# A change to a kernel

A Trainium2 kernel in raw Bass. Each change is traced through the code before it is run; then its result is given, and at the end why.

## The inputs

The reference program's inputs, by name, type and shape:

~~~text
x: float32 [16, 112, 256]
ctx_1024: float32 [16, 375, 256]
L0_attn_Wq: float32 [256, 256]
L0_attn_bq: float32 [256]
L0_attn_Wk: float32 [256, 256]
L0_attn_bk: float32 [256]
L0_attn_Wv: float32 [256, 256]
L0_attn_bv: float32 [256]
L0_attn_Wo: float32 [256, 256]
L0_attn_bo: float32 [256]
L0_attn_relpos_table: float32 [128, 256]
L0_attn_ln_gamma: float32 [256]
L0_attn_ln_beta: float32 [256]
L0_attn_Wrk: float32 [256, 256]
L0_attn_brk: float32 [256]
L0_attn_Wrq: float32 [256, 256]
L0_attn_brq: float32 [256]
L0_xattn_Wq: float32 [256, 256]
L0_xattn_Wk: float32 [256, 256]
L0_xattn_Wv: float32 [256, 256]
L0_xattn_gru_wih: float32 [768, 256]
L0_xattn_gru_whh: float32 [768, 256]
L0_xattn_gru_bih: float32 [768]
L0_xattn_gru_bhh: float32 [768]
L0_xattn_slot_norm_w: float32 [256]
L0_xattn_input_norm_w: float32 [256]
L0_ffn_w_gate: float32 [704, 256]
L0_ffn_w_up: float32 [704, 256]
L0_ffn_w_down: float32 [256, 704]
~~~

## The kernel

This version passes the check below. Parts that the changes do not touch are left out, as marked.

~~~python
from contextlib import ExitStack
import concourse.bass as bass
from concourse import mybir
F32 = mybir.dt.float32
I32 = mybir.dt.int32
ALU = mybir.AluOpType
ACT = mybir.ActivationFunctionType
AX = mybir.AxisListType
P = 128
B, S, D = 16, 112, 256
NH, HD, WIN = 16, 16, 128
M_CTX = 375
# ... lines 13 to 36 left out
def after(eng, sem, count):
    if not (isinstance(count, int) and count <= 0):
        eng.wait_ge(sem, count)
def wait_apart(eng, settled, sem, count):
    if isinstance(count, int):
        after(eng, sem, count)
    else:
        count = eng.to_reg(count)
        eng.wait_ge(*settled)
        eng.wait_ge(sem, count)
def steps(eng, n, body, head=1, tail=0):
    for i in range(head):
        body(i)
    with eng.Fori(head, n - tail) as i:
        body(i)
    for i in range(n - tail, n):
        body(i)
def by_pairs(eng, step):
    for b in range(6):
        step(b, b % 2)
    with eng.Fori(3, B // 2 - 2) as n:
        step(2 * n, 0)
        step(2 * n + 1, 1)
    for b in range(B - 4, B):
        step(b, b % 2)
def exists(b):
    return not isinstance(b, int) or 0 <= b < B
# ... lines 64 to 82 left out
def quantise(eng, q, src, done, count, i, before=None):
    if i:
        eng.wait_ge(before or done, count)
# ... lines 86 to 124 left out
def project(nc, a, ident, qk_T, v_tok, rel_T, head_mask, q_scr):
    PAIR = 2 * S
    NP = B // 2
    with ExitStack() as ctx:
# ... lines 129 to 154 left out
        s_x = [sem(f"x_in_{i}") for i in range(2)]
# ... lines 156 to 172 left out
        def _(sp):
            def load(i, slot):
                sp.dma_start(x_in[:, slot], a["x"][bass.ds(2 * i, 2)].rearrange("b s d -> s b d")).then_inc(s_x[slot], 16)
# ... lines 176 to 181 left out
            def two(n):
                for u in range(2):
                    sp.wait_ge(s_tr, 2 * n + u + 1)
                    load(2 * n + u + 2, u)
                    store(2 * n + u)
            steps(sp, NP // 2 - 1, two)
# ... lines 188 to 210 left out
        def _(act):
# ... lines 212 to 233 left out
            def pairs(n):
                for u in range(2):
                    i = 2 * n + u
                    act.wait_ge(s_tr, i + 1)
                    after(act, s_mm, i - 1)
                    act.copy(x_T[:, u].rearrange("p k b s -> p (k b s)"), tr_ps[:, u, 0:2 * PAIR]).then_inc(s_te, 1)
            steps(act, NP // 2, pairs)
        @block.tensor
        def _(pe):
# ... lines 243 to 260 left out
            def turn(i, u, count):
                pe.wait_ge(s_x[u], 16 * count)
                after(pe, s_te, i - 1)
# ... lines 264 to 268 left out
            def multiply(i, u):
                pe.wait_ge(s_te, i + 1)
                after(pe, s_qke, i)
# ... lines 272 to 275 left out
                after(pe, s_ve, i)
# ... lines 277 to 281 left out
            def pairs(n, last=False):
                turn(2 * n + 1, 1, n + 1)
                multiply(2 * n, 0)
                if not last:
# ... lines 286 to 288 left out
            with pe.Fori(1, NP // 2 - 1) as n:
                pairs(n)
            pairs(NP // 2 - 1, last=True)
        @block.vector
        def _(dve):
# ... lines 294 to 319 left out
            steps(dve, NP, pairs)
def attend(nc, ident, qk_T, v_tok, rel_T, head_mask, q_scr, o_tok):
# ... lines 322 to 324 left out
    with ExitStack() as ctx:
# ... lines 326 to 365 left out
        def _(dve):
            def spreads(half, base, which):
                src = qk_T[:, 2 * which:2 * which + 2].rearrange("p f (b t) -> p f b t", b=B)[:, half]
                for c in range(NC):
                    g = base + c
                    after(dve, s_rm, g - 3)
# ... lines 372 to 375 left out
            def add(t, b, u):
                dve.wait_ge(s_log, t + 1)
                after(dve, s_pt, t - 1)
# ... lines 379 to 385 left out
            def neg_max(t, u):
                dve.wait_ge(s_max, t + 1)
                after(dve, s_exp, t - 1)
                dve.tensor_scalar(neg_top[:, u], top[:, u], -scale, None, ALU.mult).then_inc(s_neg, 1)
            def norm(t, b, half, u):
                dve.wait_ge(s_pv, t + 1)
                after(dve, s_o, t - 1)
# ... lines 393 to 397 left out
            def half_(half):
# ... lines 399 to 409 left out
                def two(n, last=False):
                    t = t0 + 2 * n
                    logits(t + 3, 2 * n + 3, 1)
                    norm(t, 2 * n, half, 0)
                    if not last:
                        logits(t + 4, 2 * n + 4, 0)
                    norm(t + 1, 2 * n + 1, half, 1)
                steps(dve, NT // 2 - 2, two)
                two(NT // 2 - 2, last=True)
# ... lines 419 to 423 left out
        def _(act):
# ... lines 425 to 434 left out
            def evac(t, u):
                act.wait_ge(s_pt, t + 1)
                after(act, s_pv, t - 1)
                act.copy(prob_T[:, u].rearrange("s (k h) j -> s k (h j)", k=2), pt_ps[0:S, :, 0:4 * S]).then_inc(s_pte, 1)
            for half in range(2):
# ... lines 440 to 447 left out
                def two(n):
                    for u in range(2):
                        evac(t0 + 2 * n + u, u)
                        expo(t0 + 2 * n + 2 + u, u)
                steps(act, NT // 2 - 1, two)
# ... lines 453 to 455 left out
        def _(pool):
# ... lines 457 to 459 left out
            def stage(t, b, u):
                wait_apart(pool, (s_one, 2 * HH), s_log, t - 1)
                pool.tensor_copy(lhs[0:S, u], c2p[:, :, bass.ds(b * HH, HH)].rearrange("s i h -> s h i")).then_inc(s_stage, 1)
            for half in range(2):
# ... lines 464 to 470 left out
                def two(n):
                    for u in range(2):
                        stage(t0 + 2 * n + u, 2 * n + u, u)
                steps(pool, NT // 2, two)
        @block.sync
        def _(sp):
            def rows(t, b, half, u):
                after(sp, s_log, t - 1)
# ... lines 479 to 481 left out
            for half in range(2):
                def two(n):
                    for u in range(2):
                        rows(half * NT + 2 * n + u, 2 * n + u, half, u)
                steps(sp, NT // 2, two)
        @block.tensor
        def _(pe):
            def relative(base, which, half):
                for c in range(NC):
                    g = base + c
                    pe.wait_ge(s_sp, g + 1)
                    after(pe, s_re, g - 3)
# ... lines 494 to 499 left out
            def logits(t, u, count):
                pe.wait_ge(s_stage, t + 1)
                pe.wait_ge(s_rows[u], 32 * count)
                after(pe, s_add, t - 1)
# ... lines 504 to 507 left out
            def turn(t, u):
                pe.wait_ge(s_exp, t + 1)
                after(pe, s_pte, t)
# ... lines 511 to 513 left out
            def values(t, b, half, u):
                pe.wait_ge(s_pte, t + 1)
                after(pe, s_o, t - 1)
# ... lines 517 to 520 left out
            for half in range(2):
# ... lines 522 to 533 left out
                def two(n, last=False):
                    turn(t0 + 2 * n + 1, 1)
                    logits(t0 + 2 * n + 3, 1, half0 + n + 2)
                    values(t0 + 2 * n, 2 * n, half, 0)
                    turn(t0 + 2 * n + 2, 0)
                    if not last:
                        logits(t0 + 2 * n + 4, 0, half0 + n + 3)
                    values(t0 + 2 * n + 1, 2 * n + 1, half, 1)
                steps(pe, NT // 2 - 2, two)
                two(NT // 2 - 2, last=True)
# ... lines 544 to 557 left out
def join_and_fold(nc, a, ident, x_tok, x_T, w):
    NG = 6
    with ExitStack() as ctx:
        def sb(name, shape, dt=F32):
            return ctx.enter_context(nc.sbuf_tensor(name, shape, dt))
        def ps(name, shape):
            return ctx.enter_context(nc.psum_tensor(name, shape, F32))
        def sem(name):
            return ctx.enter_context(nc.semaphore(name))
        wo = sb("wo", [P, KT, D])
        bo = sb("bo_row", [S, D])
        wih = sb("wih", [P, NG, D])
        whh = sb("whh", [P, NG, D])
        wq = sb("slot_wq", [P, KT, D])
        wk = sb("slot_wk", [P, KT, D])
        wv = sb("slot_wv", [P, KT, D])
        wih_T = sb("wih_T", [P, KT, 3 * D])
        slot_w = sb("slot_w", [P, KT])
        in_w = sb("in_w", [P, KT])
        in_row = sb("in_row", [P, D])
        bih = sb("bih", [P, NG])
        bhh = sb("bhh", [P, NG])
        neg_half = sb("neg_half", [S, 1])
        x_in = sb("x_again", [S, 2, D])
        o_st = sb("o_staged", [S, 2, D])
        o_T = sb("o_T", [P, 2, KT, S])
        y = sb("y", [S, 2, D])
        y_n = sb("y_normed", [S, 2, D])
        st = sb("y_stats", [S, 2, 6])
        mv = sb("y_mean_var", [S, 2, 2])
        rs = sb("y_rstd", [S, 2, 1])
        f_ps = ps("f_ps", [P, 3, 512])
        ot_ps = ps("ot_ps", [P, 512])
        y_ps = ps("y_ps", [P, 2, 512])
        yt_ps = ps("yt_ps", [P, 512])
        banks = (f_ps[:, 0:2], y_ps)
        s_w = sem("join_weights_in")
        s_tw = sem("gate_and_score_weights_in")
        s_fw = sem("fold_weights_in")
        s_rw = sem("row_weights_in")
        s_f = sem("fold_multiplied")
        s_fs = sem("scores_folded")
        s_fe = sem("fold_evacuated")
        s_fb = sem("fold_biases")
        s_c = sem("join_constants")
        s_x = [sem(f"x_again_in_{i}") for i in range(2)]
        s_st = sem("o_staged_done")
        s_ot = sem("o_transposed")
        s_ote = sem("o_T_ready")
        s_y = sem("wo_multiplied")
        s_xb = sem("x_plus_bo")
        s_ya = sem("y_added")
        s_bn = sem("y_stats_done")
        s_mv = sem("y_mean_var_done")
        s_rs = sem("y_rstd_done")
        s_var = sem("y_var_eps")
        s_yn = sem("y_normed_ready")
        s_cp = sem("x_tok_written")
        s_yt = sem("y_transposed")
        s_yte = sem("x_T_written")
        block = ctx.enter_context(nc.Block())
        @block.sync
        def _(sp):
            def load(b, u):
                sp.dma_start(x_in[:, u], a["x"][b]).then_inc(s_x[u], 16)
            sp.dma_start(wih[:, :, :], a["xgru_wih"].rearrange("(k p) n -> p k n", p=P)).then_inc(s_tw, 16)
            sp.dma_start(wq[:, :, :], a["xWq"].rearrange("(k p) n -> p k n", p=P)).then_inc(s_tw, 16)
            for t, v in ((slot_w[:, :], a["xslot_norm_w"]), (in_row[:, :], row(a["in_row"], P))):
                sp.dma_start(t, v).then_inc(s_rw, 16)
            load(0, 0)
            load(1, 1)
            sp.dma_start(wo[:, :, :], a["Wo"].rearrange("(k p) n -> p k n", p=P)).then_inc(s_w, 16)
            sp.dma_start(bo[:, :], row(a["bo"], S)).then_inc(s_w, 16)
            with sp.Fori(0, B // 2 - 1) as n:
                for u in range(2):
                    sp.wait_ge(s_ya, 2 * n + u + 1)
                    load(2 * n + u + 2, u)
        @block.gpsimd
        def _(pool):
            pool.memset(neg_half[:, :], -0.5).then_inc(s_c, 1)
            pool.memset(w.ones[:, :], 1.0).then_inc(s_c, 1)
            pool.wait_ge(s_c, 1)
            def power(b, u):
                pool.wait_ge(s_var, b + 1)
                pool.tensor_tensor(rs[:, u], rs[:, u], neg_half[:, :], ALU.pow).then_inc(s_rs, 1)
# ... lines 643 to 657 stand in the diff
            act.dma_start(wk[:, :, :], a["xWk"].rearrange("(k p) n -> p k n", p=P)).then_inc(s_tw, 16)
            act.dma_start(wv[:, :, :], a["xWv"].rearrange("(k p) n -> p k n", p=P)).then_inc(s_fw, 16)
            act.dma_start(in_w[:, :], a["xinput_norm_w"]).then_inc(s_fw, 16)
            act.dma_start(bih[:, :], a["xgru_bih"]).then_inc(s_fw, 16)
            act.dma_start(bhh[:, :], a["xgru_bhh"]).then_inc(s_fw, 16)
            for k in range(KT):
                for i, dst in enumerate((wih_T, w.gh)):
                    act.wait_ge(s_f, 2 * k + i + 1)
                    act.copy(dst[:, k].rearrange("p (n m) -> p n m", n=2), banks[i][:, :, 0:3 * P]).then_inc(s_fe, 1)
            act.wait_ge(s_fw, 4 * 16)
            for k in range(KT):
                act.wait_ge(s_f, 5 + k)
                act.activation(w.gx[:, k].rearrange("p (n m) -> p n m", n=2), banks[k][:, :, 0:3 * P], ACT.Copy,
                               scale=in_w[:, k:k + 1]).then_inc(s_fe, 1)
            def stage(b, u):
                wait_apart(act, (s_fw, 4 * 16), s_ot, b - 1)
                act.copy(o_st[:, u], x_tok[:, b]).then_inc(s_st, 1)
            def one(b, u):
                act.wait_ge(s_ot, b + 1)
                after(act, s_y, b - 1)
                act.copy(o_T[:, u].rearrange("p k s -> p (k s)"), ot_ps[:, 0:KT * S]).then_inc(s_ote, 1)
# ... lines 679 to 701 stand in the diff
            dve.wait_ge(s_fw, 4 * 16)
            dve.tensor_tensor(w.b_rz[:, :], bih[:, 0:4], bhh[:, 0:4], ALU.add).then_inc(s_fb, 1)
            dve.tensor_scalar(w.b_hn[:, :], bhh[:, 4:6], 0.5, None, ALU.mult).then_inc(s_fb, 1)
            dve.tensor_copy(w.b_in[:, :], bih[:, 4:6]).then_inc(s_fb, 1)
            dve.wait_ge(s_fb, 1)
            dve.tensor_scalar(w.b_rz[:, :], w.b_rz[:, :], 0.5, None, ALU.mult).then_inc(s_fb, 1)
            dve.wait_ge(s_rw, 32)
            dve.wait_ge(s_fs, 1)
            for k in range(KT):
# ... lines 711 to 722 stand in the diff
                wait_apart(dve, (s_w, 32), s_bn, b + 1)
                dve.bn_aggr(mv[:, u], st[:, u]).then_inc(s_mv, 1)
                dve.wait_ge(s_mv, b + 1)
                dve.tensor_scalar(rs[:, u], mv[:, u, 1:2], LN_EPS, None, ALU.add).then_inc(s_var, 1)
            def finish(b, u):
                dve.wait_ge(s_rs, b + 1)
# ... lines 729 to 748 stand in the diff
            for k in range(KT):
                for i, src in enumerate((wih, whh)):
                    after(pe, s_fe, 2 * k + i - 1)
                    for j in range(NG):
                        mm = pe.transpose(banks[i][:, j // 3, (j % 3) * P:(j % 3 + 1) * P], src[:, j, k * P:(k + 1) * P], ident[:, :])
                    mm.then_inc(s_f, 1)
                if k == 0:
                    for kq in range(KT):
                        for e in range(KT):
                            mm = pe.matmul(f_ps[:, 2, kq * D:(kq + 1) * D], wq[:, e, kq * P:(kq + 1) * P], wk[:, e, :],
                                           start=(e == 0), stop=(e == KT - 1))
                    mm.then_inc(s_fs, 1)
            pe.wait_ge(s_fw, 4 * 16)
            for k in range(KT):
                pe.wait_ge(s_fe, 3 + k)
                for n in range(2):
                    for e in range(KT):
                        mm = pe.matmul(banks[k][:, n, 0:3 * P], wv[:, e, k * P:(k + 1) * P], wih_T[:, e, n * 3 * P:(n + 1) * 3 * P],
                                       start=(e == 0), stop=(e == KT - 1))
                mm.then_inc(s_f, 1)
            pe.wait_ge(s_w, 32)
            def turn_o(b, u):
                pe.wait_ge(s_st, b + 1)
                after(pe, s_ote, b)
                for k in range(KT):
                    mm = pe.transpose(ot_ps[:, k * S:(k + 1) * S], o_st[:, u, k * P:(k + 1) * P], ident[0:S, 0:S])
                mm.then_inc(s_ot, 1)
            def project_o(b, u):
                pe.wait_ge(s_ote, b + 1)
                after(pe, s_ya, b - 1)
                for k in range(KT):
                    mm = pe.matmul(y_ps[0:S, u, 0:D], o_T[:, u, k], wo[:, k], start=(k == 0), stop=(k == KT - 1))
                mm.then_inc(s_y, 1)
            def turn_y(b, u):
                pe.wait_ge(s_yn, b + 1)
                after(pe, s_yte, b)
                for k in range(KT):
# ... lines 786 to 807 stand in the diff
    G = B // GB
    GT = GB * S
    MT, MP = 3, M_CTX // 3
    CH = GB
    R = 3
    RMS_EPS = 1e-6
    with ExitStack() as ctx:
        def sb(name, shape, dt=F32):
            return ctx.enter_context(nc.sbuf_tensor(name, shape, dt))
        def ps(name, shape):
            return ctx.enter_context(nc.psum_tensor(name, shape, F32))
        def sem(name):
            return ctx.enter_context(nc.semaphore(name))
        cn = sb("ctx_rows", [MP, 2, GB * MT, D])
        c_T = sb("ctx_T", [P, 2, KT, GB * MT * MP])
        junk = sb("ctx_squares", [MP, CH, D])
        ssq = sb("ctx_ssq", [MP, 2, CH])
        rstd = sb("ctx_rstd", [MP, 2, CH])
        nhalf = sb("neg_halves", [MP, CH])
        eps = sb("sqrt_eps", [P, 1])
        sq = sb("h_squared", [P, KT, GT])
        rt = sb("h_rms", [P, GT])
        rsb = sb("h_scale", [P, GT])
        q_T = sb("slot_q_T", [P, KT, GT])
        ss = sb("scores", [MP, 2, MT, S])
        mx = sb("score_max", [MP, 2, MT])
        nmx = sb("score_neg_max", [MP, 2, MT])
        ex = sb("score_exp", [MP, 2, MT, S])
        sm = sb("score_sum", [MP, 2, MT])
        rsm = sb("score_rsum", [MP, 2, MT])
        at = sb("slot_attn", [MP, 2, MT, S])
        cs = sb("attn_colsum", [P, 2, S])
        up = sb("slot_update", [P, KT, GB, S])
        hn = sb("gate_hn", [P, KT, GT])
        tr = sb("gate_r", [P, KT, GT])
        tn = sb("gate_n", [P, KT, GT])
        tz = sb("gate_z", [P, KT, GT])
        dh = sb("h_minus_n", [P, KT, GT])
        q_gu = Quant(sb, "q_gu", WR, 2 * D)
        q_dn = Quant(sb, "q_dn", P, I_FF // 2)
        gate = ps("gate_ps", [P, 4, 512])
        sc = ps("score_ps", [P, 2, 512])
        u_ps = ps("update_ps", [P, 2, 512])
        s_ctx = [sem(f"ctx_in_{i}") for i in range(2)]
        s_k = sem("rounds_constants")
        s_w = sem("ffn_weights_in")
        s_qw = sem("weight_quant_chain")
        s_csq = sem("ctx_squared")
        s_cvar = sem("ctx_var")
        s_crs = sem("ctx_rstd_ready")
        s_cn = sem("ctx_normed")
        s_ct = sem("ctx_transposed")
        s_cte = sem("ctx_T_ready")
        s_sq = sem("h_squared_ready")
        s_ss = sem("h_ssq_multiplied")
        s_rt = sem("h_rms_ready")
        s_rs = sem("h_scale_ready")
        s_q = sem("q_multiplied")
        s_qe = sem("q_T_ready")
        s_hn = sem("hn_multiplied")
        s_hne = sem("hn_ready")
        s_sc = sem("scores_multiplied")
        s_ssc = sem("scores_scaled")
        s_mx = sem("score_max_ready")
        s_nm = sem("score_neg_max_ready")
        s_ex = sem("score_exp_ready")
        s_rsm = sem("score_rsum_ready")
        s_at = sem("attn_ready")
        s_up = sem("update_multiplied")
        s_c1 = sem("colsum_eps")
        s_c2 = sem("colsum_inverse")
        s_upe = sem("update_ready")
        s_r = sem("r_multiplied")
        s_re = sem("r_ready")
        s_xn = sem("xn_multiplied")
        s_rh = sem("r_hn_ready")
        s_xne = sem("n_sum_ready")
        s_n = sem("n_ready")
        s_d = sem("h_minus_n_ready")
        s_z = sem("z_multiplied")
# ... lines 888 to 891 left out
        def all_rounds(eng, one):
            with eng.Fori(0, G // 2) as gg:
                for c in range(2 * R):
                    one(6 * gg + c, 2 * gg + c // R, c // R, c % R)
# ... lines 896 to 899 left out
        def _(sp):
# ... lines 901 to 906 left out
            with sp.Fori(0, G // 2) as gg:
# ... lines 908 to 929 left out
        def _(act):
            def chunk(n, v, k, u, count):
                act.wait_ge(s_ctx[v], 16 * count)
                after(act, s_crs, n - 1)
# ... lines 934 to 947 left out
            def one(rd, g, v, r):
                h = h_of(g)
                wait_apart(act, (s_k, 2), s_h, 2 * rd + KT)
                act.activation(sq[:, :, :], h, ACT.Square).then_inc(s_sq, 1)
                act.wait_ge(s_q, rd + 1)
                act.copy(q_T[:, :, :], gate[:, 1:3, 0:GT]).then_inc(s_qe, 1)
                act.wait_ge(s_ss, rd + 1)
                act.activation(rt[:, :], sc[:, 1, 0:GT], ACT.Sqrt, bias=eps[:, :]).then_inc(s_rt, 1)
                for k in range(KT):
                    act.wait_ge(s_hn, 2 * rd + k + 1)
                    act.activation(hn[:, k], gate[:, 3 if k == 0 else 0, 0:GT], ACT.Identity, scale=0.5,
                                   bias=w.b_hn[:, k:k + 1]).then_inc(s_hne, 1)
                for b in range(GB):
                    act.wait_ge(s_nm, GB * rd + b + 1)
                    for j in range(MT):
                        ins = act.activation(ex[:, b % 2, j], ss[:, b % 2, j], ACT.Exp,
                                             bias=nmx[:, b % 2, j:j + 1], accum_out=sm[:, b % 2, j:j + 1])
                    ins.then_inc(s_ex, 1)
                for k in range(KT):
                    act.wait_ge(s_r, 2 * rd + k + 1)
                    act.activation(tr[:, k], gate[:, 1 + k, 0:GT], ACT.Tanh, scale=0.5, bias=w.b_rz[:, k:k + 1]).then_inc(s_re, 1)
                chunk(rd + 3, 1 - v, r, (3 * v + r + 1) % 2, loads(v))
                for k in range(KT):
                    act.wait_ge(s_xne, 2 * rd + k + 1)
                    act.activation(tn[:, k], tn[:, k], ACT.Tanh, bias=w.b_in[:, k:k + 1]).then_inc(s_n, 1)
                for k in range(KT):
                    act.wait_ge(s_z, 2 * rd + k + 1)
                    act.activation(tz[:, k], sc[:, k, 0:GT], ACT.Tanh, scale=0.5,
                                   bias=w.b_rz[:, 2 + k:3 + k]).then_inc(s_ze, 1)
                turned(rd + 3, 1 - v, r)
            with act.Fori(0, G // 2) as gg:
                def loads(v):
                    return gg + 1 + v
                for c in range(2 * R):
                    one(6 * gg + c, 2 * gg + c // R, c // R, c % R)
        @block.vector
        def _(dve):
# ... lines 985 to 994 left out
            def one(rd, g, v, r, gg):
# ... lines 996 to 1056 left out
            with dve.Fori(0, G // 2) as gg:
                for c in range(2 * R):
                    one(6 * gg + c, 2 * gg + c // R, c // R, c % R, gg)
        @block.tensor
        def _(pe):
# ... lines 1062 to 1069 left out
            for k in range(R):
                after(pe, s_cte, 2 * k)
# ... lines 1072 to 1077 left out
            def one(rd, g, v, r):
# ... lines 1079 to 1138 left out
            all_rounds(pe, one)
def feed_forward(nc, ident, x_tok, x_T, w_gu, w_dn, out):
# ... lines 1141 to 1145 left out
    with ExitStack() as ctx:
# ... lines 1147 to 1208 left out
        def _(sp):
            def two(n):
                for u in range(2):
                    b = 2 * n + u
                    sp.wait_ge(s_o, b + 1)
                    sp.dma_start(out[b], o_st[:, u]).then_inc(s_out[u], 16)
            with sp.Fori(0, B // 2) as n:
                two(n)
# ... lines 1217 to 1219 left out
        def _(pool):
# ... lines 1221 to 1228 left out
            def scale_x(b, u):
# ... lines 1230 to 1232 left out
                after(pool, s_tx, b - 1)
                pool.tensor_tensor(blocks(xq[:, u]), blocks(qx[u].y[:, :]), over(qx[u].scale, S, qx[u].nb), ALU.mult).then_inc(s_xq, 1)
            def scale_h(b, u):
                quantise(pool, qh[u], None, s_ph, H_STEPS * (b + 1), H_STEPS, before=s_qh)
                pool.wait_ge(s_ph, b + 1)
                after(pool, s_th, b - 1)
# ... lines 1239 to 1243 left out
            def step(b, u):
                if exists(b + 2):
                    scale_x(b + 2, u)
                if exists(b + 3):
                    pow2(b + 3, 1 - u)
                if exists(b - 2):
                    pow3(b - 2, u)
                scale_h(b, u)
            by_pairs(pool, step)
# ... lines 1253 to 1255 left out
        def _(act):
            def stage(b, u):
                wait_apart(act, (s_c, 1), s_ts, b - 1)
                act.copy(st[:, u], x_T[:, :, bass.ds(b * S, S)]).then_inc(s_st, 1)
            def xq_out(b, u):
                act.wait_ge(s_tx, b + 1)
                after(act, s_gu, b - 1)
                act.copy(xq_T[:, u].rearrange("p k s -> p (k s)"), xq_ps[:, 0:KT * S]).then_inc(s_xe, 1)
            def silu(b, u):
                act.wait_ge(s_gu, b + 1)
                after(act, s_hh, b - 1)
                act.activation(sg[:, u, 0:512], gu_ps[0:S, 0, :], ACT.Silu)
                act.activation(sg[:, u, 512:I_FF], gu_ps[0:S, 1, 0:I_FF - 512], ACT.Silu).then_inc(s_sg, 1)
            def hq_out(b, u):
                act.wait_ge(s_th, b + 1)
                after(act, s_dn, b - 1)
# ... lines 1272 to 1274 left out
            stage(0, 0)
            stage(1, 1)
# ... lines 1277 to 1288 left out
            stage(2, 0)
            def step(b, u):
                silu(b, u)
                if exists(b + 1):
                    xq_out(b + 1, 1 - u)
                if exists(b + 3):
                    stage(b + 3, 1 - u)
                if exists(b - 2):
                    hq_out(b - 2, u)
            by_pairs(act, step)
# ... lines 1299 to 1301 left out
        def _(dve):
            def start(i, b, u, s_in, y, sums, s_y, stat, mv, rs, s_v):
                if i == 0:
                    dve.wait_ge(s_in, b + 1)
                    dve.tensor_tensor(y[:, u], sums[0:S, 0:D], x_tok[:, b], ALU.add).then_inc(s_y, 1)
                elif i == 1:
                    dve.wait_ge(s_y, 3 * b + 1)
                    dve.bn_stats(stat[:, u], y[:, u]).then_inc(s_y, 1)
                elif i == 2:
                    wait_apart(dve, (s_ts, 1), s_y, 3 * b + 2)
                    dve.bn_aggr(mv[:, u], stat[:, u]).then_inc(s_y, 1)
                else:
                    dve.wait_ge(s_y, 3 * b + 3)
                    dve.tensor_scalar(rs[:, u], mv[:, u, 1:2], LN_EPS, None, ALU.add).then_inc(s_v, 1)
# ... lines 1316 to 1319 left out
            def end2(b, u):
# ... lines 1321 to 1323 left out
                after(dve, s_xq, b - 1)
# ... lines 1325 to 1330 left out
            def quant_h(i, b, u):
                if i == 0:
                    dve.wait_ge(s_hh, b + 1)
                    after(dve, s_hq, b - 1)
                quantise(dve, qh[u], hh[:, u], s_qh, H_STEPS * b + i, i)
            def end3(b, u):
                dve.wait_ge(s_p3, b + 1)
                if isinstance(b, int):
                    after(dve, s_out[u], 16 * (b // 2))
# ... lines 1340 to 1350 left out
            def step(b, u):
                hidden(b, u)
                if exists(b + 2):
                    end2(b + 2, u)
                if exists(b - 3):
                    end3(b - 3, 1 - u)
                for i in range(QK):
                    if i < H_STEPS:
                        quant_h(i, b, u)
                    if exists(b + 2) and i < X_STEPS:
                        quant_x(i, b + 2, u)
                for i in range(4):
                    if exists(b + 3):
                        start2(i, b + 3, 1 - u)
                    if exists(b - 2):
                        start3(i, b - 2, u)
            by_pairs(dve, step)
# ... lines 1368 to 1373 left out
        def _(pe):
            def turn_s(b, u):
                pe.wait_ge(s_st, b + 1)
                if isinstance(b, int) and b < 2:
                    after(pe, s_y2, b)
# ... lines 1379 to 1383 left out
            def turn_x(b, u):
                pe.wait_ge(s_xq, b + 1)
                pe.wait_ge(s_y2, 3 * min(b + 1, B - 1) + 1 if isinstance(b, int) else 3 * b + 4)
# ... lines 1387 to 1389 left out
            def gate_up(b, u):
                pe.wait_ge(s_xe, b + 1)
                after(pe, s_hh, b)
# ... lines 1393 to 1396 left out
            def turn_h(b, u):
                pe.wait_ge(s_hq, b + 1)
                after(pe, s_he, b)
# ... lines 1400 to 1403 left out
            def down(b, u):
                pe.wait_ge(s_he, b + 1)
                after(pe, s_y3, 3 * (b - 2) + 1 if exists(b - 2) else 0)
# ... lines 1407 to 1411 left out
            for i in range(2):
                for k in range(KT):
                    for half in range(2):
                        n = (i * KT + k) * 2 + half
                        after(pe, s_we, n - 1)
# ... lines 1417 to 1429 left out
            def step(b, u):
                if exists(b + 2):
                    turn_s(b + 2, u)
                if exists(b - 3):
                    down(b - 3, 1 - u)
                gate_up(b, u)
                if exists(b + 1):
                    turn_x(b + 1, 1 - u)
                if exists(b - 2):
                    turn_h(b - 2, u)
            by_pairs(pe, step)
# ... lines 1441 to 1470 left out
~~~

## The check

Each version is built for the chip and then run in the instruction-level simulator with its race detector on. The run must end, and the outputs must be finite and agree with the reference within bounds. A version can fail by a data race, a semaphore race, a deadlock, NaN or inf, wrong values, a read of memory that it has not written, or a refusal by the build. The simulator fills memory that was never written with NaN and refuses most reads of bytes that still belong to an earlier tile. The race detector takes semaphore waits and drains, with what follows from them, as order. Queue order serves between TensorE's matmuls and transposes, except in the row-tile case below; on another engine it does not order a compute instruction's write after an earlier compute instruction's read, whatever the distance. It also counts as data races, when nothing orders them, two engines on one PSUM bank and 32-partition quadrant, reads included; two matmuls from different row tiles of one tiling mode into one bank and quadrant; and two Pool instructions in which different Q7 cores both read or both write the same 16 partitions, the cores being counted from each operand's start partition. A wait on an engine's compute instruction covers its earlier compute instructions. Most reads of SBUF or PSUM bytes last written under another tensor's name are refused, padding included.

## Change 1, to the kernel above

~~~diff
--- before.py
+++ after.py
@@ -643,15 +643,12 @@
             def write(b, u):
                 wait_apart(pool, (s_c, 2), s_yn, b + 1)
                 pool.tensor_copy(x_tok[:, b], y_n[:, u]).then_inc(s_cp, 1)
-            power(0, 0)
-            def two(n, last=False):
-                power(2 * n + 1, 1)
-                write(2 * n, 0)
-                if not last:
-                    power(2 * n + 2, 0)
-                write(2 * n + 1, 1)
-            steps(pool, B // 2 - 1, two)
-            two(B // 2 - 1, last=True)
+            def step(b, u):
+                power(b, u)
+                if exists(b - 1):
+                    write(b - 1, 1 - u)
+            by_pairs(pool, step)
+            write(B - 1, 1)
         @block.scalar
         def _(act):
             act.dma_start(whh[:, :, :], a["xgru_whh"].rearrange("(k p) n -> p k n", p=P)).then_inc(s_tw, 16)
@@ -679,23 +676,19 @@
             def back(b):
                 wait_apart(act, (s_fw, 4 * 16), s_yt, b + 1)
                 act.copy(x_T[:, :, bass.ds(b * S, S)], yt_ps[:, 0:KT * S].rearrange("p (k s) -> p k s", k=KT)).then_inc(s_yte, 1)
-            stage(0, 0)
-            stage(1, 1)
-            one(0, 0)
-            def two(n, last=False):
-                if not last:
-                    stage(2 * n + 2, 0)
-                one(2 * n + 1, 1)
-                if not isinstance(n, int) or n:
-                    back(2 * n - 1)
-                if not last:
-                    stage(2 * n + 3, 1)
-                    one(2 * n + 2, 0)
-                back(2 * n)
-            two(0)
-            with act.Fori(1, B // 2 - 1) as n:
-                two(n)
-            two(B // 2 - 1, last=True)
+            for b in range(3):
+                stage(b, b % 2)
+                if b < 2:
+                    one(b, b)
+            def step(b, u):
+                if exists(b + 3):
+                    stage(b + 3, 1 - u)
+                if exists(b + 2):
+                    one(b + 2, u)
+                if exists(b - 2):
+                    back(b - 2)
+            by_pairs(act, step)
+            back(B - 2)
             back(B - 1)
         @block.vector
         def _(dve):
@@ -711,12 +704,13 @@
                 dve.scalar_tensor_tensor(out=w.scores[:, k], in0=f_ps[:, 2, k * D:(k + 1) * D], scalar=slot_w[:, k:k + 1],
                                          in1=in_row[:, :], op0=ALU.mult, op1=ALU.mult).then_inc(s_fb, 1)
             dve.wait_ge(s_w, 32)
-            def xb(b, u, count):
-                dve.wait_ge(s_x[u], 16 * count)
+            def xb(b, u):
+                dve.wait_ge(s_x[u], 8 * (b - u) + 16)
                 dve.tensor_tensor(x_in[:, u], x_in[:, u], bo[:, :], ALU.add).then_inc(s_xb, 1)
             def start(b, u):
                 dve.wait_ge(s_xb, b + 1)
                 dve.wait_ge(s_y, b + 1)
+                after(dve, s_yn, b - 1)
                 dve.tensor_tensor(y[:, u], y_ps[0:S, u, 0:D], x_in[:, u], ALU.add).then_inc(s_ya, 1)
                 dve.wait_ge(s_ya, b + 1)
                 dve.bn_stats(st[:, u], y[:, u]).then_inc(s_bn, 1)
@@ -729,20 +723,16 @@
                 after(dve, s_yt, b - 1)
                 after(dve, s_cp, b - 1)
                 dve.tensor_scalar(y_n[:, u], y[:, u], mv[:, u, 0:1], rs[:, u], ALU.subtract, ALU.mult).then_inc(s_yn, 1)
-            xb(0, 0, 1)
-            xb(1, 1, 1)
-            start(0, 0)
-            def two(n, last=False):
-                start(2 * n + 1, 1)
-                finish(2 * n, 0)
-                if not last:
-                    xb(2 * n + 2, 0, n + 2)
-                    start(2 * n + 2, 0)
-                finish(2 * n + 1, 1)
-                if not last:
-                    xb(2 * n + 3, 1, n + 2)
-            steps(dve, B // 2 - 1, two)
-            two(B // 2 - 1, last=True)
+            xb(0, 0)
+            xb(1, 1)
+            def step(b, u):
+                start(b, u)
+                if exists(b - 1):
+                    finish(b - 1, 1 - u)
+                if exists(b + 2):
+                    xb(b + 2, u)
+            by_pairs(dve, step)
+            finish(B - 1, 1)
         @block.tensor
         def _(pe):
             pe.wait_ge(s_tw, 4 * 16)
@@ -786,22 +776,16 @@
                     mm = pe.transpose(yt_ps[:, k * S:(k + 1) * S], y_n[:, u, k * P:(k + 1) * P], ident[0:S, 0:S])
                 mm.then_inc(s_yt, 1)
             turn_o(0, 0)
+            turn_o(1, 1)
             pe.wait_ge(s_fe, 6)
-            project_o(0, 0)
-            def two(n, last=False):
-                turn_o(2 * n + 1, 1)
-                if not isinstance(n, int) or n:
-                    turn_y(2 * n - 1, 1)
-                project_o(2 * n + 1, 1)
-                if not last:
-                    turn_o(2 * n + 2, 0)
-                turn_y(2 * n, 0)
-                if not last:
-                    project_o(2 * n + 2, 0)
-            two(0)
-            with pe.Fori(1, B // 2 - 1) as n:
-                two(n)
-            two(B // 2 - 1, last=True)
+            def step(b, u):
+                project_o(b, u)
+                if exists(b + 2):
+                    turn_o(b + 2, u)
+                if exists(b - 2):
+                    turn_y(b - 2, u)
+            by_pairs(pe, step)
+            turn_y(B - 2, 0)
             turn_y(B - 1, 1)
 def rounds(nc, a, ident, x_T, w, w_gu, w_dn):
     GB = 4
~~~

### Trace

1. Hunks in order.
 - Pool: `two` becomes `step` = `power(b)`, `write(b-1)`, with `write(B - 1, 1)` last. It touches rs, y_n, x_tok, s_var, s_rs, s_yn and s_cp.
 - Scalar: prologue stage0, one0, stage1, one1, stage2. Then `step` = stage(b+3), one(b+2), back(b-2), and back(14), back(15) at the end. It touches x_tok, o_st, o_T, ot_ps, yt_ps and x_T.
 - Vector: `xb` computes its own count. `start` gains `after(dve, s_yn, b - 1)`. The step is start(b), finish(b-1), xb(b+2).
 - Tensor: turn_o(1) moves before `pe.wait_ge(s_fe, 6)`. The step is project_o(b), turn_o(b+2), turn_y(b-2), then turn_y(14), turn_y(15).

2. Coverage of `by_pairs`: b = 0..5 static, n = 3,4,5 gives b = 6..11, then 12..15. Each b occurs once with u = b%2.
 - Pool writes 0..14, then 15.
 - Scalar stages 0..2 first; steps 0..12 give 3..15. one: 0,1, then 2..15 from steps 0..13. back: 0..13 from steps 2..15, then 14, 15.
 - Vector finish is 0..14, then 15; xb is 0,1, then 2..15.
 - Tensor turn_o and turn_y cover 0..15 likewise.
 Slots: stage(b+3, 1-u), one(b+2, u), write(b-1, 1-u) and finish(b-1, 1-u) all have the right parity. In the loop `exists` returns true; b-2 is at least 4 and b+3 at most 14, so every index is in range.

3. Does the new xb count match the loads? `8 * (b - u) + 16` gives b=0: 16, b=1: 16, b=2: 32, b=3: 32, b=8: 80, b=15: 128. Slot 1 receives b = 1,3,..,15, eight loads, 128 in all. The sp loop issues load(b+2) only after `s_ya` reaches b+1, and start(b) stands before xb(b+2) in the vector step. So the count is exact and only one load per slot is in flight. The in-place add on x_in[:, u] follows the DMA, which followed the read in start(b).

4. Which orders did the old tensor sequence supply? Old turn_y(b-2) stood before project_o(b), so s_y at b+1 implied finish(b-2) had completed. Now project_o(b) comes first, and that implication is gone. Question: can start(b) overwrite y[:, u], mv[:, u] or rs[:, u] while finish(b-2) still reads them? The added `after(dve, s_yn, b - 1)` waits for exactly finish(b-2), increment number b-1. For b=2 it is s_yn >= 1, finish(0); for b=8, >= 7, finish(6); for b=15, >= 14, finish(13). The wait precedes the first write of y, so it also precedes bn_aggr into mv and the add into rs. The race is closed, and finish(b-2) is already issued in step b-1, so the wait cannot block itself.

5. st[:, u]: bn_stats(b) overwrites what bn_aggr(b-2) read. The vector engine passed `dve.wait_ge(s_mv, b + 1)` for b-2 earlier, so that read is finished. rs[:, u] against Pool: finish(b-2) waited on s_rs >= b-1, so power(b-2) is done. power(b) itself waits on s_var >= b+1.

6. y_n[:, u] in finish(b): the readers are turn_y(b-2) and write(b-2). `after(dve, s_yt, b - 1)` and `after(dve, s_cp, b - 1)` cover both. Neither relied on the old order.

7. PSUM. ot_ps: turn_o(b) waits on s_ote >= b, so one(b-1) has read it; one(b) waits on s_ot >= b+1. yt_ps: turn_y(b) waits on s_yte >= b, and back waits on s_yt >= b+1. y_ps[u]: project_o(b) waits on s_ya >= b-1, the read in start(b-2). Does moving turn_o(1) ahead of the s_fe wait collide with the fold? It writes ot_ps, its own bank, after s_st >= 2 and s_ote >= 1. The fold uses f_ps and y_ps, and project_o(0), the first non-fold writer of y_ps, still follows `pe.wait_ge(s_fe, 6)`. No bank is shared across engines.

8. SBUF on Scalar. stage(b) overwrites o_st[u] after s_ot >= b-1, turn_o(b-2). one(b) overwrites o_T[u] after s_y >= b-1, project_o(b-2). x_tok: stage(b+3) reads column b+3 while Pool writes column b-1. write(b) follows s_yn >= b+1, which descends from stage(b) through turn_o, one, project_o, start and finish. back(b) touches its own x_T columns.

9. Deadlock, prologue. Scalar stage0 -> PE turn_o0 -> one0 (s_ot 1) -> stage1 -> turn_o1 (s_st 2, s_ote 1) -> one1 (s_ot 2) -> stage2 (s_ot 1). PE step 0: project_o(0) needs s_ote 1; turn_o(2) needs s_st 3 and s_ote 2, both given. Scalar step 0: stage(3) needs s_ot 2; one(2) needs s_ot 3 and s_y 1. No circle.

10. Middle trip, b=8. PE project_o(8) needs s_ote 9 (Scalar step 6) and s_ya 7 (vector start(6)). turn_o(10) needs s_st 11 (Scalar step 7) and s_ote 10 (step 7). turn_y(6) needs s_yn 7, finish(6) in vector step 7, and s_yte 6, back(5) in Scalar step 7. Scalar step 8: stage(11) needs s_ot 10 (PE step 7); one(10) needs s_ot 11 and s_y 9 (PE step 8, before turn_y); back(6) needs s_yt 7, PE step 8. Vector step 8: start(8) needs s_y 9, s_xb 9 and s_yn 7; finish(7) needs s_rs 8, s_yt 6 (PE step 7) and s_cp 6, write(5) in Pool step 6. Pool step 8: power(8) needs s_var 9 from start(8); write(7) needs s_yn 8 from finish(7). finish(7) needs power(7), Pool step 7, not the current one. Every dependency points to an earlier instruction.

11. Tail. PE step 15: project_o(15), turn_y(13), then turn_y(14) needs s_yn 15 and s_yte 14; Scalar step 15 supplies back(13). turn_y(15) needs s_yn 16, finish(15), whose s_yt need is 14, turn_y(13). It ends.

12. Semaphore counts. s_yn, s_ya, s_xb and the rest each have one incrementing engine, with one increment per b in rising order; none is cleared in these lines. start(b) waits s_xb >= b+1 while xb(b+1) may already be issued; the Trainium skill states the VectorE queue is strict FIFO, and xb(b)'s increment is the one that reaches b+1.

13. Pool pairs: power and write all have operands starting at partition 0, so each core keeps its own 16 partitions. neg_half is covered by s_c >= 1. No operand changes shape, memory or engine, and no buffer is added.

14. Weighing. The riskiest new access is start(b) writing y, mv and rs with turn_y(b-2) no longer ahead of project_o(b); `after(dve, s_yn, b - 1)` closes it exactly. Counts, slots and tails agree and no cycle appears. What remains is mostly builder behaviour with the new loop expressions. The forecast is that this version passes.

Verdict before the run: it passes the check (chance of passing: 92 in 100).

### Result

The version passed the check.

## Why change 1 passed

A near version failed with a data race:

~~~text
RaceCondition: Single-core race (core 0)
WRITE(y) without proper synchronization with prior op READ(y) which is DVE instruction #315, but this WRITE is only synchronized with DVE instructions through #313.
Prior Instruction I-3498 : DVE TensorScalarPtr wait:S[y_rstd_done]>=1 out=[dt.float32@y_normed_set:[[512, 112], [1, 256]]] in=[dt.float32@y_set:[[512, 112], [1, 256]], dt.float32@y_mean_var_set:[[4, 112], [1, 1]], dt.float32@y_rstd_set:[[2, 112], [1, 1]]] op0=AluOpType.subtract reverse0=False op1=AluOpType.mult reverse1=False apply_transpose=False is_tensor_scalar_addr=False is_scalar_tensor_tensor=False is_tensor_tensor_scan=False negate_second_output=False  update:S[y_normed_ready]++1
[cut]
~~~

From that version to this one:

~~~diff
--- before.py
+++ after.py
@@ -711,4 +711,5 @@
                 dve.wait_ge(s_xb, b + 1)
                 dve.wait_ge(s_y, b + 1)
+                after(dve, s_yn, b - 1)
                 dve.tensor_tensor(y[:, u], y_ps[0:S, u, 0:D], x_in[:, u], ALU.add).then_inc(s_ya, 1)
                 dve.wait_ge(s_ya, b + 1)
~~~

The riskiest point is `start(b, u)` writing `y[:, u]` while `finish(b-2)` still reads it.

In the passing kernel the tensor queue supplied that order. `turn_y(b-2)` waits `s_yn >= b-1` and stood before `project_o(b)`, whose `s_y` increment `start(b)` awaits. The change puts `turn_y(b - 2, u)` after `project_o(b, u)`. The remaining waits of `project_o(b)`, `s_ote >= b+1` and `s_ya >= b-1`, say nothing about `finish(b-2)`.

The added `after(dve, s_yn, b - 1)` asks for exactly that increment: 1 for b=2, 7 for b=8, 14 for b=15. `finish(b-2)` is issued in vector step b-1, so the wait cannot block itself. It also covers the later writes of `mv` and `rs`.

The near version differs by this line alone. Its message names the reader: instruction #315, waiting `S[y_rstd_done]>=1`, reading `y` and updating `y_normed_ready`, which is `finish(0)`. The unordered write is likely `start(2)`, ordered only through #313. The deciding rule is the check's: queue order on VectorE does not order a write after an earlier read. The message applies it.

The trace in hindsight. The forecast was right. Step 4 decided it: it found the order lost with `turn_y` and matched the new wait to increment b-1. The near run confirms that loss.

Step 7 has one false sentence: "No bank is shared across engines". TensorE writes and ScalarE reads both `ot_ps` and `yt_ps`, and VectorE reads `y_ps`. The waits the same step lists, with the wait of `start(b)` on `s_y >= b+1` for `y_ps`, keep those accesses apart.

The recounted xb targets (16, 32, 80, 128), the b=8 trip and the tail hold. The pass settles the doubt in step 14 about the new loop expressions for the build and simulator. Behaviour on a chip is not run.

To carry over. When a change moves a TensorE instruction whose wait stood ahead of another matmul, check which buffer reuse on VectorE that wait was ordering through the matmul's semaphore, and whether a direct wait with the exact count replaces it.
